# A change to a kernel

A Trainium2 kernel in raw Bass. Each change is traced through the code before it is run; then its result is given, and at the end why.

## The inputs

From the reference program:

~~~python
kernel_name = 'mk_conv_preact_d4_conv_nchw64_r2_c9aec5'
~~~

The reference program's inputs, by name, type and shape:

~~~text
x: float32 [4, 32, 96, 96]
L0_conv_w_qkv: float32 [96, 32]
L0_conv_rel_h: float32 [1, 14, 1, 4]
L0_conv_rel_w: float32 [1, 1, 14, 4]
L1_conv_W_ih: float32 [512, 32]
L1_conv_W_hh: float32 [512, 128]
L1_conv_b_ih: float32 [512]
L1_conv_b_hh: float32 [512]
L1_conv_W_lin: float32 [32, 128]
L1_conv_b_lin: float32 [32]
L2_conv_p_w: float32 [18, 32, 3, 3]
L2_conv_p_b: float32 [18]
L2_conv_m_w: float32 [9, 32, 3, 3]
L2_conv_m_b: float32 [9]
L2_conv_conv_w: float32 [32, 32, 3, 3]
L3_conv_M: float32 [8, 8]
~~~

## The kernel

This version passes the check below. Parts that the changes do not touch are left out, as marked.

~~~python
import itertools
from contextlib import ExitStack
import concourse.bass as bass
from concourse import mybir
F32 = mybir.dt.float32
BF16 = mybir.dt.bfloat16
I32 = mybir.dt.int32
U32 = mybir.dt.uint32
ALU = mybir.AluOpType
ACT = mybir.ActivationFunctionType
AX = mybir.AxisListType
P = 128
B, C, H, W = 4, 32, 96, 96
J = 4
R = H // J
HALO = 3
XR = R + 2 * HALO
GN_EPS = 1e-5
BLOCK = 8
WIN = BLOCK + 2 * HALO
HEADS = 4
D = C // HEADS
NB = 6
KEYS = WIN * WIN
HKEYS = KEYS // 2
HWIN = WIN // 2
QS = BLOCK * BLOCK
SCOLS = NB * BLOCK + 2 * HALO
NTERM = 6
ROWS = NTERM * 2 * D
NT = R // BLOCK
NG = 2 * NT
NU = NG * J
KR = 4
SLOTS = (3, 2, 2, 2)
# ... lines 36 to 39 left out
HID = 128
CHUNKS = ((0, 8), (8, 24), (24, 48), (48, 96))
CHUNK = max(b - a for a, b in CHUNKS)
LIN = 8
# ... lines 44 to 46 left out
HIST = 16
NTAP = 9
PADW = W + 2
NOFF = 2 * NTAP
NOUT = NOFF + NTAP
BLK = 32
NCOL = W // BLK
TROWS = R + 2
NROWS = TROWS + 1
# ... lines 56 to 58 left out
OFFSET_ROWS = ((4, 8, 8, 4), (8, 8, 8), (8, 8, 8), (8, 8, 8))
CHUNK_OF = [(p, sum(rows[:m]), rows[m]) for p, rows in enumerate(OFFSET_ROWS) for m in range(len(rows))]
CHUNKS_UPTO = [sum(len(rows) for rows in OFFSET_ROWS[:p]) for p in range(B + 1)]
UNITS = R * NCOL
UNIT_AT = [(n, u) for n, (_, _, rows) in enumerate(CHUNK_OF) for u in range(rows * NCOL)]
GUNITS = NCOL
NGRP = UNITS // GUNITS
GN = GUNITS * BLK
ADDS = 2
NADD = NGRP // ADDS
SLOTS2 = 4
RING = 6
# ... lines 71 to 77 stand in the diff
NPAIR = W // PAIR
FIRST = 4
HALVES = ((0, FIRST), (FIRST, NPAIR))
USES = ((("q", 0), ("o", 0), ("o", 1)), (("k", 0), ("k", 1)), (("v", 0), ("v", 1)), (("v", 2),))
# ... lines 82 to 84 left out
    kind, i = USES[b][s]
    of = {"q": G + 2, "k": G + 2, "v": G + 1, "o": G - 1}[kind]
# ... lines 87 to 105 left out
MISC = misc_order()
# ... lines 107 to 116 left out
    due, done = [], 0
    for n, upto in stages:
        due += [PARTS * done + PARTS * (upto - done) * (i + 1) // n for i in range(n)]
        done = upto
    return due
def first_point(due, units):
    return next(i for i, n in enumerate(due) if n >= PARTS * units)
def convolution_points(due):
    convolve_at, add_at = [], []
    for k in range(B * NGRP):
        at = first_point(due, GUNITS * (k + 1)) + 2
        if k % ADDS == 0 and k:
            at = max(at, add_at[-1] + 1)
        convolve_at.append(at)
        if k % ADDS == ADDS - 1:
            add_at.append(at + 2)
    return convolve_at, add_at
# ... lines 134 to 181 stand in the diff
    w_q, w_k, w_v, rel, head_mask, head_rows, ones_rows = l0
    w_ih, w_hh, b_ih, b_hh, w_lin, b_lin = l1
# ... lines 184 to 189 stand in the diff
    ctx = ExitStack()
    with ctx:
        def sb(name, shape, dt=F32, where=ctx):
            return where.enter_context(nc.sbuf_tensor(name, shape, dt))
        def sem(name):
            return ctx.enter_context(nc.semaphore(name))
        x = sb("x", [P, B, XR, W])
        ident = sb("ident", [P, P])
# ... lines 198 to 204 left out
        wa = sb("wa", [P, 4 * HID], BF16)
        wb = sb("wb", [P, 4 * HID], BF16)
        bw = sb("bw", [P, 4 * HID], BF16)
        blin = sb("blin", [P, 1])
        wout = sb("wout", [P, NTAP, J * C])
        obias = sb("obias", [P, 1])
# ... lines 211 to 216 stand in the diff
        var = sb("var", [P, 1])
        std = sb("std", [P, 1])
# ... lines 219 to 255 left out
            sig = sb("sig", [HID, 3, W], where=a1)
            gc = sb("gc", [HID, 2, W], where=a1)
            prod = sb("prod", [HID, 2, W], where=a1)
            tcell = sb("tcell", [HID, W], where=a1)
            hist = sb("hist", [HID, HIST, W], where=a1)
            ones = sb("ones", [96, 2 * W], BF16, where=a1)
            whh = sb("whh", [HID, 4 * HID], where=a1)
            wlin = sb("wlin", [HID, C], where=a1)
        with ExitStack() as a2:
            near = sb("near", [P, NROWS, PADW + 1], where=a2)
# ... lines 266 to 276 left out
            mask = sb("mask", [P, CH, NTAP], where=a2)
            mx0 = sb("mx0", [P, CH, NTAP], where=a2)
            mx1 = sb("mx1", [P, CH, NTAP], where=a2)
# ... lines 280 to 295 stand in the diff
        bank = [bank0[:, :]] + [gates_all[:, 512 * i:512 * (i + 1)] for i in range(4)] + [b[:, :] for b in last]
        out_ps = [bank[0][:, ADDS * GN * i:ADDS * GN * (i + 1)] for i in range(2)]
        mean_ps = bank[0][:, 2 * ADDS * GN:2 * ADDS * GN + 1]
# ... lines 299 to 304 left out
        gate = [bank[1 + n][:, 0:2 * W] for n in range(4)]
        warm_ps = bank[7][:, 0:2 * W]
        weight_ps = bank[5][:, 0:GUNITS * NTAP * 4]
        sum_ps = bank[5][:, GUNITS * NTAP * 4:GUNITS * NTAP * 4 + NTAP * C].rearrange("p (n c) -> p n c", c=C)
        lin_ps = [bank[5 if p == 0 else 7][:, 0:LIN * R] for p in range(B)]
        turn_ps = bank[1:5]
# ... lines 311 to 318 stand in the diff
        later_in = sem("later_in")
# ... lines 320 to 377 left out
        if_act = sem("if_act")
# ... lines 379 to 381 left out
        o_act = sem("o_act")
# ... lines 383 to 395 left out
        tab_stored = sem("tab_stored")
        off_done = sem("off_done")
        off_out = sem("off_out")
        raw_done = sem("raw_done")
        mask_done = sem("mask_done")
        chain = sem("chain")
# ... lines 402 to 407 left out
        samp_turned = sem("samp_turned")
        convolved = sem("convolved")
        rows_added = sem("rows_added")
        dense_consts_in = sem("dense_consts_in")
# ... lines 412 to 420 stand in the diff
        dense_read = sem("dense_read")
        dense_summed = sem("dense_summed")
# ... lines 423 to 428 left out
        MATH = 21
# ... lines 430 to 432 left out
        def wait(eng, s, value):
            if value > 0:
                eng.wait_ge(s, value)
        def windows_of(strip_rows):
            (part, parts), (row, rows), (col, _) = strip_rows.ap
# ... lines 438 to 443 stand in the diff
            def load_x(p):
                for i in range(3):
                    rows = slice((0, 11, 19)[i], (11, 19, XR)[i])
                    sp.dma_start(x[:, p, rows, :], x_in[p, :, rows, :]).then_inc(x_loaded[p][i], 16)
# ... lines 448 to 505 left out
            def sequence_parts(p):
# ... lines 507 to 509 left out
                for k, (first, last) in enumerate(CHUNKS):
                    n = len(CHUNKS) * p + k
                    sp.wait_ge(part_ready, n + 1)
                    sp.dma_start(x_parts[:, :, first:last, :], part[:, :, 0:last - first, :]).then_inc(parts_out, 16)
                    sp.wait_ge(parts_out, 16 * (n + 1))
# ... lines 515 to 520 stand in the diff
                sp.dma_start(x[C:P, p, HALO - 1, :], x[0:P - C, p, HALO + R - 1, :]).then_inc(halo_in, 16)
                sp.dma_start(x[0:P - C, p, HALO + R, :], x[C:P, p, HALO, :]).then_inc(halo_in, 16)
                sp.dma_start(cw[:, :, :].rearrange("p t o -> p (t o)"), conv_w).then_inc(taps_in, 16)
                sp.dma_start(base[:, :, :].rearrange("p u n -> p (u n)"), pix_base).then_inc(base_in, 16)
                rows_of = tables[p].rearrange("(s j r) k -> s j r k", s=PADW, j=J)
                for a, b, copies in TSTORES:
# ... lines 527 to 540 stand in the diff
                    sp.dma_start(out[p, :, BS * r:BS * (r + 1), :], image(p)[:, BS * r:BS * (r + 1), :]).then_inc(out_stored, 16)
            load_x(0)
            for dst, src in ((trows[:, :], tile_rows), (ccols[:, :], cell_cols)):
                sp.dma_start(dst, src).then_inc(dense_consts_in, 16)
# ... lines 545 to 549 left out
            for p in range(B):
                attention(p)
                sequence_parts(p)
                if p == 0:
# ... lines 554 to 560 stand in the diff
        @block.gpsimd
        def _(pool):
            n = 0
            def then(ins):
                nonlocal n
                ins.then_inc(pool_step, 1)
                n += 1
                pool.wait_ge(pool_step, n)
# ... lines 569 to 626 left out
        def _(act):
# ... lines 628 to 742 left out
            def lstm(p):
                def cast_part(k, i):
# ... lines 745 to 750 left out
                    act.activation(part[:, i, 0:T], xn[:, 0:T], ACT.Copy).then_inc(part_cast, 1)
                normalise()
                if p == 0:
                    act.wait_ge(later_in, 16 * 4)
# ... lines 755 to 760 stand in the diff
                    if p == 0:
                        act.wait_ge(f_done, tt + 1)
                        act.activation(sig[:, 0, :], gate[0][:, h:h + W], ACT.Sigmoid).then_inc(f_act, 1)
                        act.wait_ge(g_done, tt + 1)
                        act.activation(gc[:, 0, :], gate[1][:, h:h + W], ACT.Tanh).then_inc(g_act, 1)
                        act.wait_ge(i_done, tt + 1)
                        act.activation(sig[:, 1, :], gate[2][:, late:late + W], ACT.Sigmoid).then_inc(i_act, 1)
                        act.wait_ge(o_done, tt + 1)
# ... lines 769 to 785 stand in the diff
                                   bias=shift[:, p % 2, 2:3], scale=rstd[:, p % 2, 2:3]).then_inc(near_ready, 1)
                def copy_rows(i):
                    rows = TURNS[i]
                    act.wait_ge(tab_turned, len(TURNS) * p + i + 1)
                    act.activation(tab[:, :, rows[0]:rows[-1] + 1, :].rearrange("p j r k -> p r j k"),
                                   turn_ps[i % 4][0:PADW, 0:2 * P * len(rows)].rearrange("p (r j k) -> p r j k", j=J, k=2 * C),
                                   ACT.Copy).then_inc(tab_copied, 1)
# ... lines 793 to 810 left out
                for i in range(EARLY):
# ... lines 812 to 823 stand in the diff
                    wait(act, row_turned, n - 1)
                    rows = x[:, p, HALO + BS * r:HALO + BS * (r + 1), :].rearrange("p h (c w) -> p c h w", w=PAIR)
                    act.activation(xr[:, r % 2].rearrange("p c (h w) -> p c h w", w=PAIR), rows, ACT.Identity,
                                   bias=shift[:, p % 2, 3:4], scale=rstd[:, p % 2, 3:4]).then_inc(row_normed, 1)
                def evacuate(r):
                    n = NT * p + r
                    act.wait_ge(row_turned, n + 1)
                    wait(act, row_multiplied, n - 1)
                    for i, (a, b) in enumerate(HALVES):
                        act.activation(xt[:, r % 2, a:b, :], t_ps[i][:, 0:P * (b - a)].rearrange("p (c n) -> p c n", n=P),
# ... lines 834 to 880 stand in the diff
            gn_count = 0
# ... lines 882 to 907 left out
            def record(p, kind, k, pixels):
                nonlocal records_made
                to = conv_stats[:, p, 6 * k:6 * k + 6] if kind == 3 else stats[:, p % 2, kind, 6 * k:6 * k + 6]
# ... lines 911 to 922 stand in the diff
                    ins.then_inc(dense_chain, 1)
                    k += 1
                    dve.wait_ge(dense_chain, k)
                if d == 0:
                    dve.wait_ge(dense_consts_in, 32)
                then(dve.tensor_scalar(cell[:, :, :], left, float(CELL + 1), None, ALU.is_ge))
                for a in range(2, CELLS):
                    then(dve.scalar_tensor_tensor(out=cell[:, :, :], in0=left, scalar=float(CELL * a + 1), in1=cell[:, :, :],
# ... lines 931 to 939 stand in the diff
                then(dve.scalar_tensor_tensor(out=hat, in0=hat, scalar=-1.0, in1=hat, op0=ALU.mult, op1=ALU.max))
                then(dve.tensor_scalar(hat, hat, -1.0, 1.0, ALU.mult, ALU.add))
                then(dve.scalar_tensor_tensor(out=hat, in0=hat, scalar=0.0, in1=mask[:, here, :].rearrange("p u n -> p (u n)").unsqueeze(2).to_broadcast(
# ... lines 943 to 957 stand in the diff
                g = ORDINAL[uu]
                slot, (chunk, at) = g % RING, UNIT_AT[uu]
                if uu % GUNITS == 0:
                    wait(dve, weighted, 2 * g)
# ... lines 962 to 971 left out
            def add_corners(uu):
# ... lines 973 to 977 left out
                dve.tensor_tensor(sum_ps, sum_ps, got[:, slot, :, 2 * C:3 * C], ALU.add).then_inc(corners_added, 1)
                dve.wait_ge(corners_added, 2 * g + 1)
                dve.tensor_tensor(sum_ps, sum_ps, got[:, slot, :, C:2 * C], ALU.add).then_inc(corners_added, 1)
            def turn(uu):
# ... lines 982 to 988 stand in the diff
                    wait(dve, samp_turned, uu)
                    dve.tensor_tensor(samp[:, :, :], sum_ps, got[:, g % RING, :, 0:C], ALU.add).then_inc(reduced, 1)
                    dve.wait_ge(reduced, g + 1)
                    of = samp[:, :, :]
# ... lines 993 to 995 left out
            def add_rows(n):
                p, k = n // NADD, n % NADD
                dve.wait_ge(convolved, ADDS * (n + 1))
                rows = image(p)[:, ADDS * k:ADDS * (k + 1), :].rearrange("p h w -> p (h w)")
                dve.tensor_tensor(rows, out_ps[n % 2], rows, ALU.add).then_inc(rows_added, 1)
                dve.wait_ge(rows_added, n + 1)
                record(p, 3, k, rows)
            def point():
# ... lines 1004 to 1011 stand in the diff
                        weigh(parts_done // PARTS)
# ... lines 1013 to 1023 left out
            def attention(p):
# ... lines 1025 to 1085 left out
                def add_attention(G, i):
# ... lines 1087 to 1097 left out
                    if G % 2 == 1 and i == 1:
                        dve.wait_ge(x_added, n + 1)
                        for k in range(2):
                            half = top + BLOCK // 2 * k
                            record(p, 1, 2 * (G // 2) + k, image(p)[:, half:half + BLOCK // 2, :].rearrange("p h w -> p (h w)"))
# ... lines 1103 to 1108 stand in the diff
                    dve.wait_ge(x_loaded[p][i // 2], 16)
                    record(p, 0, i, image(p)[:, 4 * i:4 * i + 4, :].rearrange("p h w -> p (h w)"))
# ... lines 1111 to 1180 left out
                        load_strip(G + 3)
# ... lines 1182 to 1187 stand in the diff
                    if k >= 1:
                        dve.wait_ge(parts_out, 16 * n)
                    dve.tensor_scalar(xn[:, 0:last - first], image(p).rearrange("p f t -> p t f")[:, first:last, :],
                                      mean[:, p % 2, 1:2], rstd[:, p % 2, 1:2], ALU.subtract, ALU.mult).then_inc(y_ready, 1)
# ... lines 1192 to 1219 left out
                for t in range(W):
# ... lines 1221 to 1239 left out
                    for k, at in ((2, 1), (3, 9)):
                        if t == at:
                            columns(k)
                        if t == at + 2:
# ... lines 1244 to 1250 stand in the diff
                dve.tensor_scalar(x[0:C, p, HALO - 1, :], x[0:C, p, HALO - 1, :], 0.0, mean[0:C, p % 2, 2:3],
                                  ALU.mult, ALU.add).then_inc(near_pads, 1)
                dve.tensor_scalar(x[P - C:P, p, HALO + R:HALO + R + 2, :], x[P - C:P, p, HALO + R:HALO + R + 2, :], 0.0,
# ... lines 1254 to 1263 left out
            def pixel_math(n):
# ... lines 1265 to 1267 left out
                def then(ins):
                    nonlocal k
                    ins.then_inc(chain, 1)
                    k += 1
                    dve.wait_ge(chain, k)
# ... lines 1273 to 1298 left out
                for q, (mxq, fy) in enumerate(((mx0, rest), (mx0, frac), (mx1, rest), (mx1, frac))):
                    dve.tensor_tensor(weight[:, n % SLOTS2, 0:N, :, q], mxq[:, 0:N, :], fy[:, 0:N, NTAP:NOFF], ALU.mult).then_inc(chain, 1)
# ... lines 1301 to 1308 stand in the diff
            def transform(p):
                def add(r):
# ... lines 1311 to 1334 left out
        @block.tensor
        def _(pe):
# ... lines 1337 to 1343 stand in the diff
                pe.wait_ge(gn_aggr, i + 1)
                pe.matmul(mean_ps, quart[:, :], mv[:, 0:1], start=True, stop=True).then_inc(gn_mean, 1)
# ... lines 1346 to 1348 left out
            def convolve(k):
                n = k // ADDS
                pe.wait_ge(samp_turned, GUNITS * (k + 1))
                if k % ADDS == 0:
                    wait(pe, rows_added, n)
                at = GN * (k % ADDS)
# ... lines 1355 to 1390 stand in the diff
                point_count += 1
                while fills_done < FILL_AT[i]:
# ... lines 1393 to 1549 left out
            def lstm(p):
                def both_inputs(first):
# ... lines 1552 to 1554 left out
                    wait(pe, o_act, W * p + first)
# ... lines 1556 to 1571 stand in the diff
                def inputs(first, last, gates):
                    for k, (begin, _) in enumerate(CHUNKS):
# ... lines 1574 to 1611 left out
                if p == 0:
                    pe.wait_ge(weights_ready, 1)
# ... lines 1614 to 1619 stand in the diff
                else:
                    both_inputs(0)
                for t in range(W):
# ... lines 1623 to 1633 left out
                    if t % LIN == 0 and t > 0:
# ... lines 1635 to 1641 stand in the diff
                def turn(i):
# ... lines 1643 to 1650 left out
                def offsets(n):
# ... lines 1652 to 1655 left out
                    for half in range(2):
                        wait(pe, off_out, 2 * (n - 1) + half + 1)
                        for tap in range(NTAP):
                            top = first + rows // 2 * half + tap // 3
                            mm = pe.matmul(off_ps[half][:, 0:rows // 2 * W], cw[:, tap, :],
                                           near[:, top:top + rows // 2, tap % 3:tap % 3 + W], start=(tap == 0), stop=(tap == NTAP - 1))
# ... lines 1662 to 1679 stand in the diff
                    pe.wait_ge(row_normed, n + 1)
                    wait(pe, turned_out, 2 * n)
# ... lines 1682 to 1685 left out
                def multiply(r):
# ... lines 1687 to 1689 left out
                    for c in range(NPAIR):
                        i = c // FIRST
                        mm = pe.matmul(o_ps[i][:, P * (c - FIRST * i):P * (c - FIRST * i + 1)], xt[:, r % 2, c, :], kron[:, :],
# ... lines 1693 to 1699 stand in the diff
                        turn(r + 1)
# ... lines 1701 to 1707 left out
            for p in range(B):
# ... lines 1709 to 1715 stand in the diff
            transform(2)
            points(REST[1])
# ... lines 1718 to 1728 left out
        return nc.dram_tensor(name, array.shape, mybir.dt.from_np(array.dtype), kind="ExternalInput").ap()
# ... lines 1730 to 1754 left out
        rows = np.zeros((96, 4 * HID), np.float32)
        rows[0] = rows[32] = rows[64] = b
# ... lines 1757 to 1762 left out
    bias = np.zeros((J, BLK), np.float32)
# ... lines 1764 to 1785 left out
~~~

## The check

Each version is built for the chip and then run in the instruction-level simulator with its race detector on. The run must end, and the outputs must be finite and agree with the reference within bounds. A version can fail by a data race, a semaphore race, a deadlock, NaN or inf, wrong values, a read of memory that it has not written, or a refusal by the build. The simulator fills memory that was never written with NaN and refuses most reads of bytes that still belong to an earlier tile.

## Change 1, to the kernel above

~~~diff
--- before.py
+++ after.py
@@ -71,7 +71,7 @@
 TURNS = [(r, r + 1) for r in range(1, R + 2, 2)] + [(0,)]
 NEAR_ROWS = ((0, 9), (9, 17), (17, NROWS))
 NEAR_FOR = [next(n + 1 for n, (_, b) in enumerate(NEAR_ROWS) if max(rows) < b) for rows in TURNS]
-EARLY = 4
+EARLY = 8
 TSTORES = ((1, 9, 4), (9, 17, 8), (17, 25, 12), (25, 27, 13), (0, 1, 14))
 BS = 8
 PAIR = 2 * BS
@@ -134,48 +134,63 @@
 PARTS = 3
 TABLE_POINTS = 4
 FLUSH = 8
-ATTENDED = (0, 28, 95, 167)
+ATTENDED = (0, 28, 96, 167)
 STEPPED = (0, 59, 127, 199)
-PREPARED = (0, 66, 138, 210)
+PREPARED = (0, 68, 138, 210)
 SHARED = (213, 216, 230)
 REST = (10, 58 + FLUSH)
 DUE = due_parts()
 CONVOLVE_AT, ADD_AT = convolution_points(DUE)
 LAST = B - 1
-DENSE_GROUPS = (8, 15, 22)
-DENSE = {UNITS * LAST + GUNITS * k + i: GUNITS * d + i for d, k in enumerate(DENSE_GROUPS) for i in range(GUNITS)}
+DENSE_GROUPS = tuple((p, 20) for p in range(LAST)) + ((LAST, 8), (LAST, 15), (LAST, 22))
+DENSE = {UNITS * p + GUNITS * k + i: GUNITS * d + i for d, (p, k) in enumerate(DENSE_GROUPS) for i in range(GUNITS)}
+DENSE_UNIT = {v: uu for uu, v in DENSE.items()}
 GATHERED = [uu for uu in range(B * UNITS) if uu not in DENSE]
 ORDINAL = {uu: g for g, uu in enumerate(GATHERED)}
 DUNITS = len(DENSE)
+GSTEPS = GUNITS * NTAP
+LSTEPS = GSTEPS * LAST
 DSTEPS = DUNITS * NTAP
 CELLS = 4
 CELL = W // CELLS
 FINE = CELL + 1
 KTILES = H // 32
-FINES = ((0, 13), (13, FINE))
+HALF = C // 2 * FINE
+PIECES = 2 * KTILES
 TAPS3 = NTAP // 3
+HATS = 3
+SPREADS = 2
+SAMPLES = 2 * GUNITS
+LATER_HATS = sum(p == LAST for p, _ in DENSE_GROUPS) - 1
+LOCATIONS = GUNITS * NTAP * CELLS
 FAR = 1000.0
-def band_rows(t):
-    at = 32 * t
-    while at < 32 * (t + 1):
-        j = at // R
-        upto = min(R * (j + 1), 32 * (t + 1))
-        yield at - 32 * t, upto - 32 * t, j, at - R * j + 1
-        at = upto
+FIRST_PIECE = 14
+FIRST_HAT = 8
+def pieces_upto(t):
+    n = t - FIRST_PIECE + 1
+    return min(max(4 * (n // 2) + 3 * (n % 2), 0), PIECES * GSTEPS)
+def step_points():
+    sums = []
+    for s in range(GSTEPS):
+        half = [next(t for t in range(W) if pieces_upto(t) >= PIECES * s + KTILES * (h + 1)) for h in range(2)]
+        sums += [half[0] + 1, half[1] + 1, half[1] + 2]
+    hats = [FIRST_HAT + NTAP * n + i for n in range(3 * GUNITS) for i in range(2 * KTILES)]
+    return sums, hats
+SUM_AT, HAT_AT = step_points()
 def dense_points(due):
     resting = len(due) - REST[1] - (NT + 1) - REST[0]
     points = [*range(resting, resting + REST[0]), *range(resting + REST[0] + NT + 1, len(due))]
-    steps, done, last = [0] * len(due), 0, -1
-    for k in DENSE_GROUPS:
+    steps, done, last = [LSTEPS] * len(due), LSTEPS, -1
+    for k in (k for p, k in DENSE_GROUPS if p == LAST):
         usable = [i for i in points if i > last and due[i - 1] < PARTS * (UNITS * LAST + GUNITS * k + 1)]
         for m, i in enumerate(usable):
-            steps[i] = done + GUNITS * NTAP * (m + 1) // len(usable)
-        done += GUNITS * NTAP
+            steps[i] = done + GSTEPS * (m + 1) // len(usable)
+        done += GSTEPS
         last = usable[-1]
     for i in range(1, len(due)):
         steps[i] = max(steps[i], steps[i - 1])
     held = steps[resting + REST[0] - 1]
-    ahead = [min(n + 2, held if i < resting + REST[0] + NT + 1 else DSTEPS) if n else 0 for i, n in enumerate(steps)]
+    ahead = [min(n + 2, held if i < resting + REST[0] + NT + 1 else DSTEPS) if n > LSTEPS else LSTEPS for i, n in enumerate(steps)]
     return steps, ahead, held
 DENSE_AT, FILL_AT, DENSE_HELD = dense_points(DUE)
 def network(nc, x_in, l0, l1, l2, l3, out):
@@ -184,6 +199,8 @@
     conv_w, out_bias, pix_base, out_w, identity, quarter, tile_rows, cell_cols = l2
     m_left, m_right, same_block = l3
     tables = [nc.dram_tensor(f"sample_table{p}", [TABLE, 2 * C], F32, kind="Internal").ap() for p in range(B)]
+    planes = [nc.dram_tensor(f"planes{p}", [C, H, PADW + 1], F32, kind="Internal").ap() for p in range(B)]
+    locations = [nc.dram_tensor(f"locations{d}", [LOCATIONS, P], F32, kind="Internal").ap() for d in range(len(DENSE_GROUPS))]
     k_parts = nc.dram_tensor("k_parts", [2, P, NTERM, NB * KEYS], BF16, kind="Internal").ap()
     q_parts = nc.dram_tensor("q_parts", [2, P, NTERM, NB * 2 * QS], BF16, kind="Internal").ap()
     x_parts = nc.dram_tensor("x_parts", [P, 3, W, R], BF16, kind="Internal").ap()
@@ -211,6 +228,8 @@
         kron = sb("kron", [P, P])
         trows = sb("trows", [P, KTILES])
         ccols = sb("ccols", [P, FINE])
+        first_hat = sb("first_hat", [P, GUNITS, NTAP, FINE])
+        located = sb("located", [LOCATIONS, 1 + LATER_HATS, P])
         eps = sb("eps", [P, 1])
         mv = sb("mv", [P, 2])
         dev = sb("dev", [P, 1])
@@ -280,16 +299,19 @@
             cell = sb("cell", [P, GUNITS, NTAP], where=a2)
             other = sb("other", [P, GUNITS, NTAP], where=a2)
             inner = sb("inner", [P, GUNITS, NTAP], where=a2)
-            cell_rows = sb("cell_rows", [P, DUNITS, NTAP, CELLS], where=a2)
-            col_hat = sb("col_hat", [P, DUNITS, NTAP, FINE], where=a2)
+            cell_rows = sb("cell_rows", [P, 1 + LATER_HATS, GUNITS, NTAP, CELLS], where=a2)
         with ExitStack() as a3:
             xr = sb("xr", [P, 2, NPAIR, P], where=a3)
             xt = sb("xt", [P, 2, NPAIR, P], where=a3)
-            cells = sb("cells", [P, KTILES, FINE, C], where=a3)
-            row_hat = sb("row_hat", [P, 2, KTILES, NTAP, P], where=a3)
-            spanned = sb("spanned", [P, FINE, C], where=a3)
-            broad = sb("broad", [P, 2, TAPS3 * CELLS, 32], where=a3)
-            dsamp = sb("dsamp", [P, DUNITS, NTAP, C], where=a3)
+        with ExitStack() as a4:
+            sb("steps_below", [P, 10440], where=a4)
+            cells = sb("cells", [P, KTILES, C, FINE], where=a4)
+            row_hat = sb("row_hat", [P, HATS, KTILES, TAPS3, P], where=a4)
+            sb("maths_below", [P, 929], where=a4)
+            spread = sb("spread", [P, SPREADS, NTAP, P], where=a4)
+            spanned = sb("spanned", [P, C, FINE], where=a4)
+            dsamp = sb("dsamp", [P, SAMPLES, NTAP, C], where=a4)
+            later_hat = sb("later_hat", [P, LATER_HATS, GUNITS, NTAP, FINE], where=a4)
         bank0 = ctx.enter_context(nc.psum_tensor("bank0", [P, 512], F32))
         gates_all = ctx.enter_context(nc.psum_tensor("gates", [P, 2048], F32))
         last = [ctx.enter_context(nc.psum_tensor(f"bank{i}", [P, 512], F32)) for i in range(5, 8)]
@@ -311,8 +333,11 @@
         off_ps = bank[6:8]
         t_ps = bank[1:3]
         o_ps = bank[3:5]
+        both_gate = [bank[1][:, 0:2 * W], bank[2][:, 0:2 * W], bank[2][:, 2 * W:4 * W], bank[3][:, 0:2 * W]]
+        both_if = bank[2][:, 0:4 * W].rearrange("p (g m) -> p g m", g=2)
         dense_ps = (bank[1:3], bank[3:5])
-        spread_ps = bank[6:8]
+        step_dense_ps = (bank[4], bank[6])
+        located_ps = [b[0:LOCATIONS, 0:P] for b in bank[1:4]]
         x_loaded = [[sem(f"x_loaded{p}{i}") for i in range(3)] for p in range(B)]
         quart_in = sem("quart_in")
         consts_in = sem("consts_in")
@@ -412,9 +437,11 @@
         cells_in = sem("cells_in")
         dense_chain = sem("dense_chain")
         dense_ready = sem("dense_ready")
-        rows_broad = sem("rows_broad")
-        rows_spread = sem("rows_spread")
-        spread_read = sem("spread_read")
+        plane_stored = sem("plane_stored")
+        rows_turned = sem("rows_turned")
+        rows_copied = sem("rows_copied")
+        rows_stored = sem("rows_stored")
+        spread_in = [sem(f"spread_in{i}") for i in range(SPREADS)]
         hat_begun = sem("hat_begun")
         hat_ready = sem("hat_ready")
         dense_filled = sem("dense_filled")
@@ -438,6 +465,13 @@
             return bass.AP(strip_rows.tensor, strip_rows.offset, [[part, parts], [BLOCK * col, NB], [row, rows], [col, WIN]])
         def image(p):
             return x[:, p, HALO:HALO + R, :]
+        def hats_of(d):
+            late = d - LAST
+            return first_hat if late <= 0 else later_hat[:, late - 1]
+        def sums_of(s, h):
+            return (step_dense_ps[h] if s < LSTEPS else dense_ps[s % 2][h])[:, 0:HALF]
+        def groups_of(p):
+            return [d for d, (of, _) in enumerate(DENSE_GROUPS) if of == p]
         block = ctx.enter_context(nc.Block())
         @block.sync
         def _(sp):
@@ -515,6 +549,8 @@
                     for row, piece in enumerate((0, 1, 2, 0)):
                         sp.dma_start(xs[C * row:C * (row + 1), :, first:last, :].rearrange("c j t f -> c j (t f)"),
                                      x_parts[:, piece, first:last, :].rearrange("(j c) t f -> c j (t f)", j=J)).then_inc(xs_in[k], 16)
+                    if k == 1 and p > 0:
+                        load_cells(p - 1)
             def prepare(p):
                 sp.wait_ge(lin_added, W // LIN * (p + 1))
                 wait(sp, tab_stored, 16 * len(TSTORES) * p)
@@ -527,14 +563,18 @@
                     sp.wait_ge(tab_copied, len(TURNS) * p + copies)
                     sp.dma_start(rows_of[:, :, a:b, :].rearrange("s j r k -> s j (r k)"),
                                  tab[:, :, a:b, :].rearrange("s j r k -> s j (r k)")).then_inc(tab_stored, 16)
-            def load_cells():
-                sp.wait_ge(tab_stored, 16 * len(TSTORES) * B)
-                pixels = tables[LAST].rearrange("(s j r) k -> j r s k", s=PADW, j=J)
+                sp.dma_start(planes[p].rearrange("c (j r) s -> j c (r s)", j=J), near[:, 1:1 + R, :].rearrange("p r s -> p (r s)")).then_inc(
+                    plane_stored, 16)
+                for i, d in enumerate(groups_of(p)):
+                    sp.wait_ge(rows_copied, d + 1)
+                    sp.dma_start(locations[d], located[:, i, :]).then_inc(rows_stored, 16)
+            def load_cells(p):
+                sp.wait_ge(plane_stored, 16 * (p + 1))
                 for t in range(KTILES):
                     for a in range(CELLS):
-                        for first, last, j, r in band_rows(t):
-                            sp.dma_start(cells[32 * a + first:32 * a + last, t],
-                                         pixels[j, r:r + last - first, CELL * a + 1:CELL * a + 1 + FINE, 0:C]).then_inc(cells_in, 16)
+                        sp.dma_start(cells[32 * a:32 * (a + 1), t],
+                                     planes[p][:, 32 * t:32 * (t + 1), CELL * a + 1:CELL * a + 1 + FINE].rearrange("c y f -> y c f")).then_inc(
+                                         cells_in, 16)
             def store_rows(p):
                 for r in range(NT):
                     sp.wait_ge(row_added, 2 * (NT * p + r + 1))
@@ -554,7 +594,7 @@
                     for later in range(1, B):
                         load_x(later)
                 prepare(p)
-            load_cells()
+            load_cells(LAST)
             for p in range(B):
                 store_rows(p)
             sp.wait_ge(out_stored, 16 * NT * B)
@@ -755,6 +795,10 @@
                 for k in range(2):
                     for i in range(2):
                         cast_part(k, i)
+                hats_done = 0
+                if p > 0:
+                    for v in range(GUNITS * (p - 1), GUNITS * (p - 1) + SPREADS):
+                        load_spread(v)
                 for t in range(W):
                     tt = W * p + t
                     h, late = W * (t % 2), W * ((t + 1) % 2)
@@ -769,17 +813,20 @@
                         act.activation(sig[:, 2, :], gate[3][:, late:late + W], ACT.Sigmoid).then_inc(o_act, 1)
                     else:
                         act.wait_ge(g_done, tt + 1)
-                        act.activation(gc[:, 0, :], gate[0][:, h:h + W], ACT.Tanh)
+                        act.activation(gc[:, 0, :], both_gate[0][:, h:h + W], ACT.Tanh)
                         act.wait_ge(if_done, tt - W + 1)
-                        act.activation(sig[:, 0:2, :], gates_all[:, 512:1536].rearrange("p (g m) -> p g m", g=2)[:, :, h:h + W],
-                                       ACT.Sigmoid).then_inc(if_act, 1)
+                        act.activation(sig[:, 0:2, :], both_if[:, :, h:h + W], ACT.Sigmoid).then_inc(if_act, 1)
                         act.wait_ge(o_done, tt + 1)
-                        act.activation(sig[:, 2, :], gate[3][:, h:h + W], ACT.Sigmoid).then_inc(o_act, 1)
+                        act.activation(sig[:, 2, :], both_gate[3][:, h:h + W], ACT.Sigmoid).then_inc(o_act, 1)
                     act.wait_ge(cell_done, tt + 1)
                     act.activation(tcell[:, :], gc[:, 1, :], ACT.Tanh).then_inc(tanh_done, 1)
                     for k, at in ((2, 2), (3, 10)):
                         if t in (at, at + 2):
                             cast_part(k, (t - at) // 2)
+                    while p > 0 and hats_done < len(HAT_AT) and HAT_AT[hats_done] <= t:
+                        n, i = hats_done // (2 * KTILES), hats_done % (2 * KTILES)
+                        row_hat_part(3 * GUNITS * (p - 1) + n, i, GUNITS * p)
+                        hats_done += 1
             def prepare(p):
                 def near_rows(a, b):
                     act.activation(near[:, a:b, 1:1 + W], x[:, p, HALO - 1 + a:HALO - 1 + b, :], ACT.Identity,
@@ -812,12 +859,16 @@
                     copy_rows(i)
                 offsets(CHUNKS_UPTO[p])
                 for i in range(EARLY, len(TURNS)):
-                    if i == 9:
+                    copy_rows(i)
+                    if i == 11:
                         masks(CHUNKS_UPTO[p])
-                    copy_rows(i)
                 for n in range(CHUNKS_UPTO[p] + 1, CHUNKS_UPTO[p + 1]):
                     offsets(n)
                     masks(n)
+                for i, d in enumerate(groups_of(p)):
+                    act.wait_ge(rows_turned, d + 1)
+                    wait(act, rows_stored, 16 * d if i == 0 else 0)
+                    act.activation(located[:, i, :], located_ps[i], ACT.Copy).then_inc(rows_copied, 1)
             def transform(p):
                 def normed(r):
                     n = NT * p + r
@@ -834,47 +885,53 @@
                                        ACT.Copy).then_inc(turned_out, 1)
                 normalise()
                 act.wait_ge(tab_stored, 16 * len(TSTORES) * B)
+                act.wait_ge(plane_stored, 16 * B)
                 for r in range(NT):
                     normed(r)
                 for r in range(NT):
                     evacuate(r)
-            def broaden(n):
+            def load_spread(v):
+                d, u = v // GUNITS, v % GUNITS
+                act.wait_ge(rows_stored, 16 * (d + 1))
+                wait(act, hat_begun, 3 * KTILES * (v - SPREADS + 1))
+                rows = locations[d].rearrange("(u n a) s -> u a n s", u=GUNITS, a=CELLS)
+                for a in range(CELLS):
+                    act.dma_start(spread[32 * a:32 * (a + 1), v % SPREADS], rows[u, a].unsqueeze(0).to_broadcast([32, NTAP, P])).then_inc(
+                        spread_in[v % SPREADS], 16)
+            def row_hat_part(n, i, units):
                 v, h = n // 3, n % 3
-                if v % GUNITS == 0 and h == 0:
-                    act.wait_ge(dense_ready, v // GUNITS + 1)
-                wait(act, rows_spread, n - 1)
-                act.activation(broad[:, n % 2], cell_rows[:, v, TAPS3 * h:TAPS3 * (h + 1), :].rearrange("p n a -> p (n a)").unsqueeze(2).to_broadcast(
-                    [P, TAPS3 * CELLS, 32]), ACT.Copy).then_inc(rows_broad, 1)
-            def row_hats(v):
-                wait(act, dense_filled, NTAP * (v - 1))
-                for h in range(3):
-                    n = 3 * v + h
-                    if n == 0:
-                        broaden(0)
-                    if n + 1 < 3 * DUNITS:
-                        broaden(n + 1)
-                    act.wait_ge(rows_spread, n + 1)
-                    to = [row_hat[:, v % 2, t, TAPS3 * h:TAPS3 * (h + 1), :].rearrange("p n s -> p (n s)") for t in range(KTILES)]
-                    for t in range(KTILES):
-                        ins = act.activation(to[t], spread_ps[n % 2][:, 0:TAPS3 * P], ACT.Abs, bias=trows[:, t:t + 1]).then_inc(hat_begun, 1)
-                    act.wait_ge(hat_begun, KTILES * (n + 1))
-                    act.sem_inc(spread_read, 1)
-                    for t in range(KTILES):
-                        act.activation(to[t], to[t], ACT.Relu, bias=ccols[:, 0:1], scale=-1.0).then_inc(hat_ready, 1)
+                t = i % KTILES
+                to = row_hat[:, n % HATS, t].rearrange("p n s -> p (n s)")
+                if i == 0:
+                    act.wait_ge(spread_in[v % SPREADS], 16 * CELLS * (v // SPREADS + 1))
+                    wait(act, dense_filled, 2 * TAPS3 * (n - HATS + 1))
+                if i < KTILES:
+                    of = spread[:, v % SPREADS, TAPS3 * h:TAPS3 * (h + 1), :].rearrange("p n s -> p (n s)")
+                    act.activation(to, of, ACT.Abs, bias=trows[:, t:t + 1]).then_inc(hat_begun, 1)
+                    return
+                act.wait_ge(hat_begun, KTILES * n + t + 1)
+                act.activation(to, to, ACT.Relu, bias=ccols[:, 0:1], scale=-1.0).then_inc(hat_ready, 1)
+                if (h, i) == (2, 2 * KTILES - 1) and v + SPREADS < units:
+                    load_spread(v + SPREADS)
+            def row_hats(n):
+                for i in range(2 * KTILES):
+                    row_hat_part(n, i, DUNITS)
             for p in range(B):
                 attention(p)
                 lstm(p)
                 prepare(p)
-            act.wait_ge(tab_stored, 16 * len(TSTORES) * B)
-            act.wait_ge(chain, MATH * len(CHUNK_OF))
-            act.wait_ge(dense_consts_in, 32)
-            row_hats(0)
+            begin = GUNITS * LAST
+            for later in range(begin, begin + SPREADS):
+                load_spread(later)
+            for n in range(3 * begin, 3 * begin + HATS):
+                row_hats(n)
             transform(0)
             transform(1)
-            row_hats(1)
+            for n in range(3 * begin + HATS, 3 * begin + 5):
+                row_hats(n)
             transform(2)
-            for later in range(2, DUNITS):
-                row_hats(later)
+            for n in range(3 * begin + 5, 3 * DUNITS):
+                row_hats(n)
             transform(3)
         @block.vector
         def _(dve):
@@ -911,12 +968,12 @@
                 dve.bn_stats(to, pixels).then_inc(stats_done, 1)
                 records_made += 1
             def dense_positions(d):
-                u = GUNITS * DENSE_GROUPS[d]
-                n = next(n for n, (p, first, rows) in enumerate(CHUNK_OF) if p == LAST and NCOL * first <= u < NCOL * (first + rows))
+                of, u = DENSE_GROUPS[d][0], GUNITS * DENSE_GROUPS[d][1]
+                n = next(n for n, (p, first, rows) in enumerate(CHUNK_OF) if p == of and NCOL * first <= u < NCOL * (first + rows))
                 here = slice(u - NCOL * CHUNK_OF[n][1], u - NCOL * CHUNK_OF[n][1] + GUNITS)
                 py, px = pos[:, here, 0:NTAP], pos[:, here, NTAP:NOFF]
                 left = flo[:, here, NTAP:NOFF]
-                units = slice(GUNITS * d, GUNITS * (d + 1))
+                i = d - groups_of(of)[0]
                 k = 16 * d
                 def then(ins):
                     nonlocal k
@@ -931,9 +988,9 @@
                                                   op0=ALU.is_ge, op1=ALU.add))
                 for a in range(CELLS):
                     then(dve.tensor_scalar(other[:, :, :], cell[:, :, :], float(a), FAR, ALU.not_equal, ALU.mult))
-                    then(dve.tensor_tensor(cell_rows[:, units, :, a], other[:, :, :], py, ALU.add))
+                    then(dve.tensor_tensor(cell_rows[:, i, :, :, a], other[:, :, :], py, ALU.add))
                 then(dve.scalar_tensor_tensor(out=inner[:, :, :], in0=cell[:, :, :], scalar=float(-CELL), in1=px, op0=ALU.mult, op1=ALU.add))
-                hat = col_hat[:, units].rearrange("p u n f -> p (u n) f")
+                hat = hats_of(d).rearrange("p u n f -> p (u n) f")
                 then(dve.tensor_tensor(hat, ccols[:, :].unsqueeze(1).to_broadcast([P, GUNITS * NTAP, FINE]),
                                        inner[:, :, :].rearrange("p u n -> p (u n)").unsqueeze(2).to_broadcast([P, GUNITS * NTAP, FINE]),
                                        ALU.subtract))
@@ -943,15 +1000,19 @@
                     [P, GUNITS * NTAP, FINE]), op0=ALU.max, op1=ALU.mult))
                 assert k == 16 * (d + 1)
                 dve.sem_inc(dense_ready, 1)
-            def dense_sum(s):
+            def dense_sum(s, h):
                 v, n = s // NTAP, s % NTAP
-                dve.wait_ge(dense_filled, s + 1)
-                wait(dve, dense_summed, s)
-                for h, (a, b) in enumerate(FINES):
-                    dve.tensor_tensor(spanned[:, a:b, :], dense_ps[s % 2][h][:, 0:C * (b - a)].rearrange("p (f c) -> p f c", c=C),
-                                      col_hat[:, v, n, a:b].unsqueeze(2).to_broadcast([P, b - a, C]), ALU.mult).then_inc(dense_read, 1)
+                d, u = v // GUNITS, v % GUNITS
+                if h < 2:
+                    dve.wait_ge(dense_filled, 2 * s + h + 1)
+                    wait(dve, dense_summed, s)
+                    dve.tensor_tensor(spanned[:, C // 2 * h:C // 2 * (h + 1), :], sums_of(s, h).rearrange("p (c f) -> p c f", f=FINE),
+                                      hats_of(d)[:, u, n, :].unsqueeze(1).to_broadcast([P, C // 2, FINE]), ALU.mult).then_inc(dense_read, 1)
+                    return
                 dve.wait_ge(dense_read, 2 * s + 2)
-                dve.tensor_reduce(dsamp[:, v, n, :], spanned[:, :, :].rearrange("p f c -> p c f"), AX.X, ALU.add).then_inc(dense_summed, 1)
+                if n == 0 and v >= SAMPLES:
+                    dve.wait_ge(samp_turned, DENSE_UNIT[v - SAMPLES] + 1)
+                dve.tensor_reduce(dsamp[:, v % SAMPLES, n, :], spanned[:, :, :], AX.X, ALU.add).then_inc(dense_summed, 1)
             def weigh(uu):
                 if uu in DENSE:
                     return
@@ -982,7 +1043,7 @@
                 k, i = uu // GUNITS, uu % GUNITS
                 if uu in DENSE:
                     dve.wait_ge(dense_summed, NTAP * (DENSE[uu] + 1))
-                    of = dsamp[:, DENSE[uu]]
+                    of = dsamp[:, DENSE[uu] % SAMPLES]
                 else:
                     g = ORDINAL[uu]
                     dve.wait_ge(corners_added, 2 * g + 2)
@@ -1004,8 +1065,8 @@
                 nonlocal point_count, parts_done, adds_done, dense_done
                 i = point_count
                 point_count += 1
-                while dense_done < DENSE_AT[i]:
-                    dense_sum(dense_done)
+                while 3 * LSTEPS <= dense_done < 3 * DENSE_AT[i]:
+                    dense_sum(dense_done // 3, dense_done % 3)
                     dense_done += 1
                 while parts_done < DUE[i]:
                     if parts_done % PARTS == 0:
@@ -1103,6 +1164,7 @@
                 if p == 0:
                     dve.memset(pv_ps[:, :], 0.0).then_inc(pv_zero, 1)
                 wait(dve, tab_stored, 16 * len(TSTORES) * p)
+                wait(dve, plane_stored, 16 * p)
                 dve.memset(strip[:, 0, :, 0:HALO], 0.0).then_inc(edges_zero, 1)
                 dve.memset(strip[:, 1, :, SCOLS - HALO:SCOLS], 0.0).then_inc(edges_zero, 1)
                 for i in range(6):
@@ -1182,6 +1244,7 @@
                 for i in range(2):
                     add_attention(NG - 1, i)
             def lstm(p):
+                nonlocal dense_done
                 def columns(k):
                     first, last = CHUNKS[k]
                     n = len(CHUNKS) * p + k
@@ -1244,7 +1307,13 @@
                             rest_part(k)
                         if t == at + 4:
                             last_part(k)
+                    while p > 0 and dense_done < 3 * GSTEPS * p and SUM_AT[dense_done - 3 * GSTEPS * (p - 1)] <= t:
+                        dense_sum(dense_done // 3, dense_done % 3)
+                        dense_done += 1
                     point()
+                while dense_done < 3 * GSTEPS * p:
+                    dense_sum(dense_done // 3, dense_done % 3)
+                    dense_done += 1
                 add_linear(W // LIN - 1)
             def prepare(p):
                 combine(p, 2, 6)
@@ -1301,8 +1370,8 @@
                     k += 1
                 dve.wait_ge(index_ready, n + 1)
                 dve.sem_inc(chain, (n + 1) * MATH - k - 1)
-                for d, group in enumerate(DENSE_GROUPS):
-                    if p == LAST and first <= GUNITS * group < first + N:
+                for d in groups_of(p):
+                    if first <= GUNITS * DENSE_GROUPS[d][1] < first + N:
                         dense_positions(d)
                 dve.sem_inc(chain, 1)
                 dve.wait_ge(chain, (n + 1) * MATH)
@@ -1337,7 +1406,7 @@
             gn_count = 0
             point_count = 0
             groups_done = 0
-            fills_done = 0
+            fills_done = LSTEPS
             def combine():
                 nonlocal gn_count
                 i = gn_count
@@ -1355,36 +1424,27 @@
                 for tap in range(NTAP):
                     mm = pe.matmul(out_ps[n % 2][:, at:at + GN], wout[:, tap, :], turned[:, k % 2, tap, :], start=(tap == 0), stop=(tap == NTAP - 1))
                 mm.then_inc(convolved, 1)
-            def spread_rows(v):
-                if v == 0:
-                    pe.wait_ge(off_out, 2 * len(CHUNK_OF))
-                for h in range(3):
-                    spread_third(v, h)
-            def spread_third(v, h):
-                n = 3 * v + h
-                pe.wait_ge(rows_broad, n + 1)
-                wait(pe, spread_read, n - 1)
-                for i in range(TAPS3):
-                    mm = pe.transpose(spread_ps[n % 2][:, P * i:P * (i + 1)],
-                                      broad[:, n % 2, CELLS * i:CELLS * (i + 1), :].rearrange("p a y -> p (a y)"), ident[:, :])
-                mm.then_inc(rows_spread, 1)
+            def dense_piece(s, h, t):
+                v, n = s // NTAP, s % NTAP
+                late = s >= LSTEPS
+                if (h, t) == (0, 0):
+                    if s % GSTEPS == 0:
+                        pe.wait_ge(cells_in, 16 * KTILES * CELLS * min(v // GUNITS + 1, B))
+                    pe.wait_ge(hat_ready, KTILES * (3 * v + n // TAPS3 + 1))
+                if t == 0:
+                    wait(pe, dense_read, 2 * (s - (2 if late and s >= LSTEPS + 2 else 1)) + h + 1)
+                mm = pe.matmul(sums_of(s, h), row_hat[:, 3 * v % HATS + n // TAPS3, t, n % TAPS3, :],
+                               cells[:, t, C // 2 * h:C // 2 * (h + 1), :].rearrange("p c f -> p (c f)"), start=(t == 0), stop=(t == KTILES - 1))
+                if t == KTILES - 1:
+                    mm.then_inc(dense_filled, 1)
             def dense_fill(s):
-                v, n = s // NTAP, s % NTAP
-                if n % 3 == 0 and v + 1 < DUNITS:
-                    spread_third(v + 1, n // 3)
-                if s == 0:
-                    pe.wait_ge(cells_in, 16 * CELLS * sum(1 for t in range(KTILES) for _ in band_rows(t)))
-                if s in (0, DENSE_HELD):
-                    transformed = 2 if s == 0 else 3
+                if s in (LSTEPS, DENSE_HELD):
+                    transformed = 2 if s == LSTEPS else 3
                     pe.wait_ge(turned_out, 2 * NT * transformed)
                     pe.wait_ge(row_added, 2 * NT * transformed)
-                pe.wait_ge(hat_ready, KTILES * (3 * v + n // TAPS3 + 1))
-                wait(pe, dense_read, 2 * (s - 1))
-                for t in range(KTILES):
-                    for h, (a, b) in enumerate(FINES):
-                        mm = pe.matmul(dense_ps[s % 2][h][:, 0:C * (b - a)], row_hat[:, v % 2, t, n, :],
-                                       cells[:, t, a:b, :].rearrange("p f c -> p (f c)"), start=(t == 0), stop=(t == KTILES - 1))
-                mm.then_inc(dense_filled, 1)
+                for h in range(2):
+                    for t in range(KTILES):
+                        dense_piece(s, h, t)
             def point():
                 nonlocal point_count, groups_done, fills_done
                 i = point_count
@@ -1556,16 +1616,16 @@
                     xin = xs[:, :, first:first + 2, :].rearrange("p j t f -> p t j f")
                     for n, g in enumerate(BOTH_GATE_OF):
                         w = slice(HID * g, HID * (g + 1))
-                        pe.matmul(gate[n], wa[:, w], xin, start=True, stop=False, skip_group_check=True)
-                        pe.matmul(gate[n], wb[:, w], xin, start=False, stop=False, skip_group_check=True)
-                        mm = pe.matmul(gate[n], bw[0:96, w], ones[0:96, :], start=False, stop=(first == 0), skip_group_check=True)
+                        pe.matmul(both_gate[n], wa[:, w], xin, start=True, stop=False, skip_group_check=True)
+                        pe.matmul(both_gate[n], wb[:, w], xin, start=False, stop=False, skip_group_check=True)
+                        mm = pe.matmul(both_gate[n], bw[0:96, w], ones[0:96, :], start=False, stop=(first == 0), skip_group_check=True)
                         if first == 0 and n != 1:
                             mm.then_inc((g_done, None, if_done, o_done)[n], 1)
                 def both_recurrence(t):
                     pe.wait_ge(hid_done, W * p + t)
                     h = W * (t % 2)
                     for n, g in enumerate(BOTH_GATE_OF):
-                        mm = pe.matmul(gate[n][:, h:h + W], whh[:, HID * g:HID * (g + 1)], hist[:, (t - 1) % HIST, :], start=False, stop=True,
+                        mm = pe.matmul(both_gate[n][:, h:h + W], whh[:, HID * g:HID * (g + 1)], hist[:, (t - 1) % HIST, :], start=False, stop=True,
                                        skip_group_check=True)
                         if n != 1:
                             mm.then_inc((g_done, None, if_done, o_done)[n], 1)
@@ -1614,6 +1674,7 @@
                     pe.wait_ge(later_in, 16 * 4)
                 pe.wait_ge(bias_ones, p + 1)
                 pe.wait_ge(steps_in, 32 * (p + 1))
+                pieces_done = 0
                 if p == 0:
                     inputs(0, 2, (0, 1))
                     inputs(0, 1, (2, 3))
@@ -1635,7 +1696,12 @@
                         linear(t // LIN - 1)
                     elif p == 0 and t < W - 1:
                         keep_warm()
+                    while p > 0 and pieces_done < pieces_upto(t):
+                        s, at = GSTEPS * (p - 1) + pieces_done // PIECES, pieces_done % PIECES
+                        dense_piece(s, at // KTILES, at % KTILES)
+                        pieces_done += 1
                     point()
+                assert p == 0 or pieces_done == PIECES * GSTEPS
                 pe.wait_ge(hid_done, W * (p + 1))
                 linear(W // LIN - 1)
             def prepare(p):
@@ -1662,18 +1728,23 @@
                         mm.then_inc(off_done, 1)
                         point()
                 combine()
+                wait(pe, dense_read, 2 * GSTEPS * p)
                 for i in range(EARLY):
                     turn(i)
                 point()
                 offsets(CHUNKS_UPTO[p])
                 for i in range(EARLY, len(TURNS)):
                     turn(i)
-                    if i % 4 == 3:
+                    if i in (9, 11):
                         point()
                 point()
                 for n in range(CHUNKS_UPTO[p] + 1, CHUNKS_UPTO[p + 1]):
                     offsets(n)
                 pe.wait_ge(tab_copied, len(TURNS) * (p + 1))
+                for i, d in enumerate(groups_of(p)):
+                    pe.wait_ge(dense_ready, d + 1)
+                    pe.transpose(located_ps[i], cell_rows[:, i].rearrange("p u n a -> p (u n a)"),
+                                 ident[:, :]).then_inc(rows_turned, 1)
             def transform(p):
                 def turn(r):
                     n = NT * p + r
@@ -1693,7 +1764,8 @@
                                        start=True, stop=True)
                     mm.then_inc(row_multiplied, 1)
                 combine()
-                wait(pe, dense_read, 2 * fills_done)
+                if fills_done > LSTEPS:
+                    pe.wait_ge(dense_read, 2 * fills_done)
                 turn(0)
                 for r in range(NT):
                     if r + 1 < NT:
@@ -1709,7 +1781,6 @@
                 attention(p)
                 lstm(p)
                 prepare(p)
-            spread_rows(0)
             transform(0)
             transform(1)
             points(REST[0])
~~~

### Trace

1. The hunks, in order.
- Constants: `EARLY` 4 to 8, `ATTENDED` and `PREPARED`. There are now six dense groups: one for each of p = 0..2 and three for p = 3. `pieces_upto`, `SUM_AT` and `HAT_AT` are new.
- DRAM: `planes` and `locations` are added.
- SBUF: `first_hat`, `located`, a smaller `cell_rows`, and region a4 with `cells`, `row_hat`, `spread`, `spanned`, `dsamp`, `later_hat`.
- PSUM: `both_gate` and `both_if` occupy banks 1, 2, 3. `step_dense_ps` is banks 4 and 6, and `located_ps` is banks 1..3.
- Semaphores: `plane_stored`, `rows_turned`, `rows_copied`, `rows_stored`, `spread_in[2]`.
- SP: plane and location stores, and `load_cells(p)`.
- ACT: hats built inside `lstm`, moved LSTM reads, location evacuation, `load_spread`.
- DVE: half sums, and `dense_positions` for every p.
- PE: `dense_piece`, both-gate matmuls on the new slices, location transposes, moved points.

2. Constants. NCOL = 96/32 = 3, so GUNITS = 3, GSTEPS = 27, LSTEPS = 81, DUNITS = 18, DSTEPS = 162. KTILES = 3 and PIECES = 6. FINE = 25, HALF = 16*25 = 400 floats, which is 1600 bytes and fits one bank. LOCATIONS = 3*9*4 = 108, so `located_ps` uses 108 partitions and 128 columns. Shapes agree.

3. Does the piece schedule finish? It needs 6*27 = 162 pieces. At t = 14, n = 1 gives 3. At t = 41, n = 28 gives 56. At t = 94, n = 81 gives 160+3 = 163, capped at 162. The assertion on `pieces_done` holds. The last reduction is due at t = 96, and the trailing `while dense_done < 3 * GSTEPS * p` on DVE takes it.

4. Can hats and pieces wait on each other? Third n of the hats is issued at t = 8+9n to 13+9n. PE needs third 1 at piece index 18. At t = 22, n = 9 gives 19 pieces, so PE needs it at t = 22, and ACT issues its last Relu at t = 22. ACT at that iteration waits for PE gate matmuls placed before the pieces, and for DVE's `cell_done`, which stands behind sums of pieces from earlier iterations only, so there is no cycle here. Reuse of `row_hat` slot n%3 waits for `2 * TAPS3 * (n - HATS + 1)`: for n = 3 that is 6 fills, three steps of two halves, exactly third 0. By t = 35 PE has 44 pieces, far beyond 18. This closes.

5. PSUM reuse of the step sums. `dense_piece(s, h, 0)` waits `dense_read >= 2*(s-1)+h+1`. For s = 1, h = 0 that is 1, the read of step 0's half 0. DVE increments in the order half 0, half 1. For s = 81 the sum reaches a different bank pair and the wait covers step 80. For s = 83 it is 2*81+h+1, the previous user of parity 1. The rings are guarded.

6. `spread`: each load makes four DMAs of 16, so 64 per unit per slot, and ACT waits `16 * CELLS * (v // SPREADS + 1)`. The reload for v waits `hat_begun` 9*(v-1), the Abs reads of unit v-2. The next user on a slot is issued only after the earlier one's full count was met. No mixed count arises.

7. The location path. `dense_ready` reaches d+1 after `dense_positions(d)`. PE then transposes 108 columns, ACT copies, SP stores, and ACT loads after `rows_stored` 16*(d+1). The three stores of p = 3 share a semaphore, so 16*4 alone could be met early by parts of stores 4 and 5. SP waits `rows_copied` between them but not `rows_stored`. For d = 3, `load_spread(9)` waits 64 while the later stores may already be issued. Is that a semaphore race? The Trainium skill's DMA page says two in-flight DMAs sharing a semaphore can meet a partial threshold early. Here, increments from stores 4 or 5 can contribute to 64. Whether this is caught depends on the checker, and other streams, such as `tab_stored`, are waited on at full totals. It stays a possible fault.

8. Operands in a4. Placement under the other regions depends on omitted allocations, so the overlap cannot be settled. The explicit `sb("steps_below", [P, 10440])` shows 41760 bytes kept clear for step buffers.

9. LSTM for p > 0. `both_gate = [bank[1][:, 0:2W], bank[2][:, 0:2W], bank[2][:, 2W:4W], bank[3][:, 0:2W]]`. With W = 96, gate 1 has columns 0..191 of bank 2 and gate 2 has columns 192..383 of bank 2. Formerly each gate had its own bank. Does anything clear bits between the two groups?

10. `both_inputs(first)` runs n = 0..3. At n = 1: `pe.matmul(both_gate[1], wa, xin, start=True...)`, then wb and the bias with start=False. Bits of columns 0..191 are set and data holds the input part. At n = 2 the same starts with `start=True` on columns 192..383. The PSUM page of the Trainium skill states that a `first_mm` matmul clears the written bits of the whole 2 KiB bank for the quadrants it writes, leaving data. HID = 128 outputs cover all four quadrants. So the bits of columns 0..191 are now clear.

11. `both_recurrence(1)`: h = 96, and for n = 1 the call is `pe.matmul(both_gate[1][:, 96:192], whh..., start=False)`. The bit is clear, so the matmul overwrites. The input, weight and bias part of that gate is lost. Gate 2 keeps its bits and accumulates. At t = 0 there is no recurrence, so the value is right.

12. A middle trip: a later input pair again does gate 1 then gate 2, and both recurrences of the pair overwrite their own halves of gate 1. The last trip, t = 95, is the same. So for p = 1, 2, 3 one of the two sigmoid gates in bank 2 sees only the recurrent term from t = 1 on. Does anything restore the bits? No write between sets the bits of the columns that gate 1's recurrence then writes, and `skip_group_check=True` only silences the group check.

13. Are the values finite? The sigmoid bounds the gate, and the overwrite leaves finite recurrent sums. The LSTM result reaches x through the linear layer and then every later layer. A gate missing its input and bias moves hidden states greatly.

14. Bank conflicts there: ACT reads `both_if` in bank 2 after `if_done`, which follows gate 2's matmul. The next write in that bank waits `hid_done` or `o_act`. Bank 3's matmul is separate. No collision comes first.

15. `EARLY = 8` and the prepare points: the old loop met `i % 4 == 3` at 7 and 11, and the new one meets 9 and 11, two points again. The mask move to i = 11 depends on omitted lines. For PE, `wait(pe, dense_read, 54*p)` before `turn` covers bank 4 and bank 6 reuse, and DVE finishes those sums before `prepare`.

16. Weighing. The shared bank 2 is certain on every schedule: gate 2's start clears gate 1's bits before gate 1's recurrence. The `rows_stored` sharing is only possible and comes much later. The forecast is a run that ends with finite but wrong values.

Verdict before the run: it gives wrong values (chance of passing: 20 in 100).

### Result

The version failed with a semaphore race.

~~~text
SemaphoreRace: Activation (I-15790) waits for semaphore $228 rows_stored >= 64, which can be met by SP (I-1343) (incremented it to 64) and also by SP (I-1345) (incremented it to 80): on hardware the wait may pass after either.
~~~

## Trying a fix

Step 7 found this: Activation's wait for `rows_stored >= 64` needs store d = 3 (I-1343, to 64), but d = 4 (I-1345, to 80) is issued without a wait for it. SP must await the earlier stores before each location store, ordering the increments for all three late groups.

~~~diff
--- before.py
+++ after.py
@@ -568,4 +568,5 @@
                 for i, d in enumerate(groups_of(p)):
                     sp.wait_ge(rows_copied, d + 1)
+                    wait(sp, rows_stored, 16 * d)
                     sp.dma_start(locations[d], located[:, i, :]).then_inc(rows_stored, 16)
             def load_cells(p):
~~~

Stores 4 and 5 are now issued only after 64 and 80 have arrived, so their increments follow every increment that Activation's waits count. SP waits only for stores it already issued, which adds no cycle and no space. The remaining risk is large: gates 1 and 2 share bank 2 with separate `start=True` matmuls, so wrong values may have been hidden behind the race. Chance of passing: 56 in 100.

The patched version gave wrong values.

~~~text
output 0 (4, 32, 96, 96): relative error 6.304e-02 (under 2e-2 is asked for); farthest at (1, 12, 85, 13): -1.4317245483398438 for -0.5001529455184937
~~~

### A second try, on top of the first

The semaphore race is gone; the wrong values that it hid now show. The error, 6.304e-02 against 2e-2, is farthest at batch 1, and `both_inputs` serves p = 1 to 3. Steps 9 to 12 hold: the change put `both_gate[1]` and `both_gate[2]` in columns 0..191 and 192..383 of bank 2. Gate 1's start clears the bank and its three matmuls set its bits; gate 2's `wa` matmul starts too and clears them. `both_recurrence` then overwrites gate 1's input and bias sum. One start per input pair must serve both gates: gate 1's start has already cleared gate 2's columns, so gate 2's `wa` without start overwrites there, and its later matmuls add. That keeps `both_if` in one bank. Gates 0 and 3 have banks 1 and 3 and keep their starts.

~~~diff
--- before.py
+++ after.py
@@ -1618,5 +1618,5 @@
                     for n, g in enumerate(BOTH_GATE_OF):
                         w = slice(HID * g, HID * (g + 1))
-                        pe.matmul(both_gate[n], wa[:, w], xin, start=True, stop=False, skip_group_check=True)
+                        pe.matmul(both_gate[n], wa[:, w], xin, start=(n != 2), stop=False, skip_group_check=True)
                         pe.matmul(both_gate[n], wb[:, w], xin, start=False, stop=False, skip_group_check=True)
                         mm = pe.matmul(both_gate[n], bw[0:96, w], ones[0:96, :], start=False, stop=(first == 0), skip_group_check=True)
~~~

Every input pair issues gate 1 before gate 2, so gate 2's bits are clear at its `wa` matmul even when its bank holds an older pair. Gate 1's bits survive to both recurrences, and both gates add. No wait, count or allocation changes. The remaining risk is a further numeric fault in the dense path or in left-out lines, but the known loss of one gate's input term explains an error of this size. Chance of passing: 86 in 100.

The patched version passed the check.

The passing run bears out both cures together, and neither was run on a chip. Both mend the program itself. The first gives up the overlap of the three location stores of p = 3; nothing of the change is taken back. "SP must await the earlier stores" is too strong: an Activation wait for the total, 96, would also order the reads. "One start per input pair must serve both gates" is too strong as well: a bank for each gate, as before the change, would also keep gate 1's bits.

## Why change 1 failed

The Trainium skill's DMA page gives the first rule: with two DMAs in flight on one semaphore, a partial threshold may pass early. An increment that a wait does not count is safe when ordered after the wait or after the increments it counted.

A chip could be harmed. By that page's rule, if both access patterns of a store keep 108 as their slowest dimension, k = 12 and each store adds 16 − 12 = 4 at once. Increments of the fifth store can stand in for missing ones of the fourth, and ACT could load `locations[3]` before all of it has landed (not run).

The second rule is the PSUM page's zero region: a start clears written bits beyond its own columns. Before the change each gate had its own bank, and `rows_stored` did not exist.

The trace in hindsight. Step 7 had the cause, down to `load_spread(9)` and 64, but left it with "Whether this is caught depends on the checker". Step 16 then ranked it below the bank fault as "only possible". The printed lines already sufficed: no `rows_stored` wait stands between the stores, and 64 is below the total 96. The comparison with `tab_stored` missed that this difference is decisive. Step 16 also took program order for failure order: wrong finite values appear only when outputs are compared after the run, while a race stops the run. Step 1 is wrong on one point that did not matter here: `cell_rows` is not smaller. It held 9·9·4 = 324 floats a partition before the change, and holds 3·3·9·4 = 324 after it.

Steps 9 to 12 hold. The run after the first try gave finite wrong values, as step 16 forecast, and the patched version, with `start=(n != 2)`, passed.

To carry over. When a change adds several DMAs that raise one semaphore, check for each wait that every increment it does not count is ordered after the wait, or after the increments that it counts. A wait for the total, an issuer that awaits each DMA before the next, or a semaphore for each DMA gives this. When two accumulation groups come to share a bank and the same quadrants, check that no start falls while the other group still has matmuls to add. To forecast which fault is reported first, rank an unordered partial threshold above a wrong-value fault, since the race check stops the run before outputs are compared.
